# A change to a kernel

A Trainium2 kernel in raw Bass. Each change is traced through the code before it is run; then its result is given, and at the end why.

## The inputs

The reference program's inputs, by name, type and shape:

~~~text
L0_attn_x: float32 [8, 256, 128]
L0_attn_w_qkv: float32 [384, 128]
L0_attn_w_out: float32 [128, 128]
L0_ffn_w_gate_w: float32 [128, 8]
L0_ffn_w_gate_b: float32 [8]
L0_ffn_W1: float32 [8, 128, 32]
L0_ffn_b1: float32 [8, 32]
L0_ffn_W2: float32 [8, 32, 128]
L0_ffn_b2: float32 [8, 128]
L1_attn_w_kv_down: float32 [128, 128]
L1_attn_w_kv_up: float32 [128, 2048]
L1_attn_w_q: float32 [128, 1024]
L1_attn_w_out: float32 [1024, 128]
L1_ffn_w_in: float32 [512, 128]
L1_ffn_w_out: float32 [128, 256]
L1_ffn_w1: float32 [512, 128]
L1_ffn_w2: float32 [8, 128, 256]
L1_ffn_wg: float32 [2, 128]
L1_ffn_we: float32 [8, 128]
L1_ffn_gb: float32 [2]
L1_ffn_eb: float32 [8]
~~~

## The kernel

This version passes the check below. Parts that the changes do not touch are left out, as marked.

~~~python
from contextlib import ExitStack
import concourse.bass as bass
from concourse import mybir
F32 = mybir.dt.float32
F32R = mybir.dt.float32r
BF16 = mybir.dt.bfloat16
ALU = mybir.AluOpType
ACT = mybir.ActivationFunctionType
AX_X = mybir.AxisListType.X
B, S, D = 8, 256, 128
C = S // 128
NT = B * C
LH, LD = 16, 8
E = 8
SUB = 32
K_TOP = S // 2
NH, HD = 16, 64
NP = NH // 2
HID = 256
LN_EPS = 1e-5
EPS = 1e-6
KV = LH * (LD + 1) * LD
CUTS = dict(hid=1024, exp=2048, ffn=256)
CHUNK = sum(CUTS.values()) // NT
PARTS = (slice(0, 2), slice(2, 6), slice(6, NT))
NK = B * NP
# ... lines 27 to 34 stand in the diff
GATE_LINKS = sum(GATE_PARTS)
def build(nc, x_in, wqkv0, wout0, wgate0, bgate0, w1_0, b1_0, w2_0, b2_0, wcut, wgate1, bgate1, wdt_in, wraw_in,
          c_ident, c_identb, c_causal, c_maskneg, c_expand, c_rows, c_desc, out):
    with ExitStack() as ctx:
# ... lines 39 to 42 left out
        X = sb("X", [128, NT, D])
        wqkv = sb("wqkv", [128, 3 * D])
        wo0 = sb("wo0", [128, D])
        wg0 = sb("wg0", [128, E])
# ... lines 47 to 52 left out
        whi, wlo = (sb(n, [128, NT * CHUNK], F32R) for n in ("whi", "wlo"))
# ... lines 54 to 57 left out
        whic, wloc = (w[:, :].rearrange("p (k c) -> p k c", k=NT) for w in (whi, wlo))
        (wh_hi, wh_lo), (we_hi, we_lo), (wf_hi, wf_lo) = (parts[n] for n in ("hid", "exp", "ffn"))
        wdt = sb("wdt", [128, D])
        fold = sb("fold", [128, 1 + NP])
        A_hi, A_lo, N_hi, N_lo = (sb(n, [128, NH * D], F32R) for n in ("A_hi", "A_lo", "N_hi", "N_lo"))
        kvT = sb("kvT", [128, 2, NP, D])
# ... lines 64 to 68 left out
        causal = sb("causal", [128, 128])
# ... lines 70 to 74 left out
        stats = sb("stats", [128, NT, 6])
        mv = sb("mv", [128, NT, 2])
        veps = sb("veps", [128, NT])
        rstd = sb("rstd", [128, NT])
        neghalf = sb("neghalf", [128, NT])
        rstd3 = rstd[:, :, None]
        shift = sb("shift", [128, NT])
        xn = sb("xn", [128, C, D])
# ... lines 83 to 87 left out
        kv = early[:, 0:3 * KV].rearrange("p (n a) -> p n a", n=3)
# ... lines 89 to 95 left out
        gate = sb("gate", [128, NT, E])
        ga, gb_, gc, gd = (sb(f"g{i}", [128, NT, E]) for i in range(4))
        gm = sb("gm", [128, NT, 1])
        gs = sb("gs", [128, NT, 1])
# ... lines 100 to 105 left out
        hs = early[:, 0:B * 2 * S].rearrange("p (b n t) -> p b n t", b=B, n=2)
        hm = mid[:, 0:4 * S].rearrange("p (r n t) -> p r n t", r=2, n=2)
# ... lines 108 to 110 left out
        x1T = sb("x1T", [128, B, S])
        x1n = kvT[:, 1, 0:C, :]
# ... lines 113 to 116 left out
        wq_raw, wo_raw = (wraw[:, n, :].rearrange("p (k a) -> p k a", k=NP) for n in (2, 3))
# ... lines 118 to 128 left out
        acc2 = sums[:, :, 512:768].rearrange("p c (e d) -> p c e d", e=2)
        acc1 = sums[:, :, 768:896]
        PS = ctx.enter_context(nc.psum_tensor("PS", [128, 8, 512], F32))
        PSf = PS[:, :, :].rearrange("p k c -> p (k c)")
# ... lines 133 to 143 stand in the diff
            f_ha f_hb f_th f_th2 f_g f_ghi f_glo f_sh f_ex f_pr f_ad f_s1 f_y f_r1""".split()
        s = {n: sem(n) for n in names}
        apart_regs = []
        def wait_apart(eng, *waits):
# ... lines 148 to 185 left out
        def chunks(eng, stages):
            for p in range(NT + 10):
                for lag, stage in stages:
                    k = p - lag
                    if 0 <= k < NT:
                        stage(k, k % C, k // C)
# ... lines 192 to 195 left out
        def from_(k, n):
            return not isinstance(k, int) or k >= n
        def a_steps(eng, stages, first=-2, last=NK + 12):
            for i in range(first, last):
                for stage in stages:
                    stage(i)
        def next_slot(i):
            b, r = i // NP, i % NP
            if r == NP - 1 and b + 2 < B:
                return "spread", b + 2
            if r == 0 and 0 <= b < B - 1:
                return "outputs", b + 1
            if r == 4 and 0 <= b < B - 1:
                return "turn", b + 1
            if r in (2, 3) and 1 <= b < B:
                return ("turn3", "logits3")[r - 2], b - 1
            return None, None
        def upto(n, most):
            return min(n, most) if isinstance(n, int) else n
        def mm3(pe, dst, w, m, start=True, stop=True, skip=False):
# ... lines 216 to 218 left out
        LG = PS[:, 4, 3 * D:4 * D].rearrange("p (n e) -> p n e", n=NT)
        @block.sync
        def _(sp):
            for n, T in enumerate(PARTS):
                sp.dma_start(X[:, T, :], x_in[:, T, :]).then_inc(s[f"ld_x{n}"], 16)
                if n == 0:
                    for dst, src in ((ident, c_ident), (wqkv, wqkv0)):
                        sp.dma_start(dst[:], src).then_inc(s["ld_w0"], 16)
            for dst, src in ((causal, c_causal), (wo0, wout0), (wg0, wgate0)):
                sp.dma_start(dst[:], src).then_inc(s["ld_wa"], 16)
            for n in range(2):
                sp.dma_start(wstage[:, n, :], wcut[:, n, :]).then_inc(s[f"ld_st{n}"], 16)
            for dst, src in ((bg0, bgate0), (w1a, w1_0), (b1a, b1_0), (w2a, w2_0), (b2a, b2_0),
                             (expand, c_expand), (rows, c_rows), (identb, c_identb), (maskneg, c_maskneg),
                             (desc, c_desc), (wg1, wgate1), (bg1, bgate1)):
                sp.dma_start(dst[:], src).then_inc(s["ld_w1"], 16)
            sp.dma_start(wdt[:], wdt_in).then_inc(s["ld_w2"], 16)
            for n in range(4):
                sp.dma_start(wraw[:, n, :], wraw_in[:, n, :]).then_inc(s["ld_w2"], 16)
# ... lines 238 to 241 left out
            with sp.Fori(0, B) as b:
                sp.wait_ge(s["f_y"], b + 1)
                sp.dma_start(out[:, b, :, :], X[:, :, :].rearrange("p (b c) d -> p b c d", c=C)[:, b, :, :]).then_inc(s["out_done"], 16)
            sp.wait_ge(s["out_done"], 16 * B)
        Xb = X[:, :, :].rearrange("p (b c) d -> p b c d", c=C)
# ... lines 247 to 250 left out
        def made_tiles(i):
            of_n, p0, e = made_part(i)
            pair = ((A_hi, A_lo), (N_hi, N_lo))[of_n]
            return [w[:, :].rearrange("p (k e a) -> p k e a", k=NP, e=2)[:, p0:p0 + 4, e, :] for w in pair]
        @block.gpsimd
        def _(pool):
# ... lines 257 to 261 left out
            pool.memset(neghalf[:], -0.5).then_inc(s["nh"], 1)
            pool.wait_ge(s["nh"], 1)
            def root(stage, n, T=slice(0, C)):
                pool.wait_ge(s[stage + "_va"], n)
                pool.tensor_tensor(rstd[:, T], veps[:, T], neghalf[:, T], ALU.pow).then_inc(s[stage + "_rs"], 1)
            def key_values(k, c, b):
                if c == 0 and from_(k, 4):
                    pool.wait_ge(s["s1_pre"], k - 2)
                if c == 1 and from_(k, 2):
                    pool.wait_ge(s["s1_pre"], k - 1)
                pool.wait_ge(s["s1_vs"], k + 1)
                pool.wait_ge(s["s1_phi"], k + 1)
                slot = kv[:, b % 2, :] if c == 0 else kv[:, 2, :]
                pool.tensor_tensor(slot.rearrange("p (e h d) -> p e h d", e=LD + 1, h=LH),
                                   v9[:, c, :, :][:, :, :, None].broadcast_to([128, LD + 1, LH, LD]),
                                   qk[:, c, D:2 * D].rearrange("p (h d) -> p h d", h=LH)[:, None, :, :].broadcast_to([128, LD + 1, LH, LD]),
                                   ALU.mult).then_inc(s["s1_kv"], 1)
            def cut_low(k, c, b):
# ... lines 280 to 302 stand in the diff
                pool.wait_ge(s["s1_rs2"], 3 * b + 2)
                pool.tensor_tensor(rstd[:, T], veps[:, T], neghalf[:, T], ALU.pow).then_inc(s["s1_rs2"], 1)
                pool.wait_ge(s["s1_rs2"], 3 * b + 3)
                pool.tensor_tensor(shift[:, T], shift[:, T], rstd[:, T], ALU.mult).then_inc(s["s1_sh"], 1)
            chunks(pool, ((7, root1), (2, key_values), (2, cut_low), (2, last_root), (2, fold_out)))
            def made_low(i):
                pool.wait_ge(s["m_32"], i + 1)
                pool.wait_ge(s["m_hi"], i + 1)
                hi, lo = made_tiles(i)
                pool.tensor_tensor(lo, made32[:, i % 2], hi.bitcast(F32), ALU.subtract).then_inc(s["m_lo"], 1)
# ... lines 313 to 316 left out
            pool.memset(b2b, 0.0).then_inc(s["s3_b2"], 1)
            pool.wait_ge(s["s3_b2"], 1)
            pool.tensor_tensor(b2b[0:B * E], b2a[:, None, :].broadcast_to([B * E, B, D]), rows[:, :, None].broadcast_to([B * E, B, D]),
                               ALU.mult).then_inc(s["s3_b2"], 1)
            for i in range(2, 8):
                made_low(i)
            pool.wait_ge(s["m_p"], 8)
            pool.memset(u129[:, :, :, :, D:D + 1], 1.0).then_inc(s["ones"], 1)
            root("s3", 1, slice(C, 2 * C))
            def causal_zeros(i):
                if not 0 <= i < NK:
                    return
                pool.wait_ge(s["a_exp"], i + 1)
                for blk in (pT[:, i % 2, 0:2 * S].rearrange("k (h q) -> k h q", h=2)[:, :, 0:128],
                            pT[:, i % 2, 2 * S:3 * S].rearrange("k (h q) -> k h q", h=2)):
# ... lines 332 to 343 stand in the diff
                    pool.wait_ge(s["f_pr"], 2 * n + 2)
                    pool.tensor_tensor(acc4[:, c], prod[:, c, 0:4, :], prod[:, c, 4:8, :], ALU.add).then_inc(s["f_ad"], 1)
                    pool.wait_ge(s["f_ad"], 2 * n + 1)
                    pool.tensor_tensor(acc2[:, c], acc4[:, c, 0:2, :], acc4[:, c, 2:4, :], ALU.add).then_inc(s["f_ad"], 1)
# ... lines 348 to 350 left out
                    pool.tensor_tensor(acc1[:, c], acc2[:, c, 0, :], acc2[:, c, 1, :], ALU.add).then_inc(s["f_s1"], 1)
# ... lines 352 to 354 left out
        def _(act):
            def turned_output(k, c, b):
                act.wait_ge(s["s1_oT"], k + 1)
                if from_(k, 2):
                    act.wait_ge(s["s1_pr"], k - 1)
                act.copy(oT[:, 128 * c:128 * c + 128], PS[:, 6, 128:256]).then_inc(s["s1_oTs"], 1)
            def turned_tokens(k, c, b):
                act.wait_ge(s["s1_xT"], k + 1)
                if from_(k, 2):
                    act.wait_ge(s["s1_qkv"], k - 1)
                act.copy(xT[:, 128 * c:128 * c + 128], PS[:, 6, 0:128]).then_inc(s["s1_xTs"], 1)
            def exponentials(k, c, b):
                act.wait_ge(s["s1_qkv"], k + 1)
                act.activation(neg[:], PS[:, 7, 0:2 * D], ACT.Relu, scale=-1.0).then_inc(s["s1_rel"], 1)
                if from_(k, 2):
                    act.wait_ge(s["s1_kv"], k - 1)
                act.copy(v9[:, c, 0:LD, :], PS[:, 7, 2 * D:3 * D].rearrange("p (h e) -> p e h", h=LH)).then_inc(s["s1_vs"], 1)
                if from_(k, 2):
                    act.wait_ge(s["s1_phi"], k - 1)
                act.wait_ge(s["s1_rel"], k + 1)
                act.activation(ex[:, c, :], neg[:], ACT.Exp, scale=-1.0).then_inc(s["s1_exp"], 1)
            def cut_high(k, c, b):
                act.wait_ge(s[f"ld_st{c}"], 16 * (b + 1))
                act.copy(whic[:, k, :], wstage[:, c, :]).then_inc(s["w_hi"], 1)
            act.wait_ge(s["ones"], 1)
            act.activation(warm[:], ones[0:1, 0:1], ACT.Exp)
            def keys_values(i):
                act.wait_ge(s["m_kv"], i + 1)
                act.activation(kvT[:, i // 2, 4 * (i % 2):4 * (i % 2) + 4, :], PS[:, KEYS_BANKS[i], :].rearrange("p (k a) -> p k a", k=4),
                               ACT.Copy, scale=1.0 if i // 2 else float(HD) ** -0.5).then_inc(s["m_kvs"], 1)
            def first_keys(k, c, b):
# ... lines 386 to 398 stand in the diff
            def turned1(k, c, b):
                if c == 0:
# ... lines 401 to 407 stand in the diff
                    last = act.activation(hs[:, b, half, :], PS[:, b % 2, S * half:S * half + S], ACT.Gelu, bias=b1a[:, half:half + 1])
                last.then_inc(s["s3_g"], 1)
            def made_high(i):
                act.wait_ge(s["m_p"], i + 1)
                if i >= 2:
                    act.wait_ge(s["m_lo"], i - 1)
                ps = PS[:, 7 - i % 2, :].rearrange("p (k a) -> p k a", k=4)
                act.copy(made32[:, i % 2], ps).then_inc(s["m_32"], 1)
                act.copy(made_tiles(i)[0], ps).then_inc(s["m_hi"], 1)
# ... lines 417 to 428 stand in the diff
            act.activation(warm[:], ones[0:1, 0:1], ACT.Exp)
            def high_tokens(b, bank):
                act.wait_ge(s["s3_xT"], b + 1)
                act.copy(x2_hi[:, b, :], PS[:, bank, 0:S]).then_inc(s["s3_hi"], 1)
            high_tokens(0, 4)
            act.wait_ge(s["ones"], 2)
            def high_queries(i):
# ... lines 436 to 441 left out
                act.copy(q_hi[:, k % RING], PS[:, 0, :].rearrange("p (h t) -> p h t", h=2)).then_inc(s["a_qh"], 1)
# ... lines 443 to 449 left out
            def maxima(i):
# ... lines 451 to 455 left out
                for c in range(C):
                    for h in range(2):
                        row = 32 * (2 * c + h)
                        last = act.copy(q_hi[0:1, k % RING, h, 128 * c:128 * c + 128], PS[row:row + 1, 1, 0:128])
                last.then_inc(s["a_mc"], 1)
            def keep_values(i):
# ... lines 462 to 467 left out
                act.copy(u129[:, g // 2 % RING, g % 2, :, 0:D], PS[:, 7, :].rearrange("p (h d) -> p h d", h=4)).then_inc(s["a_us"], 1)
            def turned3(b):
# ... lines 470 to 472 left out
                act.copy(xT[:], PS[:, 7, 0:S]).then_inc(s["a3_xs"], 1)
                act.copy(x3_hi[:, b, :], PS[:, 7, 0:S]).then_inc(s["a3_hi"], 1)
            def logits3(b):
                act.wait_ge(s["a3_lg"], b + 1)
                lg = PS[:, 7, 0:C * 10].rearrange("p (c e) -> p c e", c=C)
                act.copy(gateb[:, b, :, :], lg[:, :, 2:10])
# ... lines 479 to 484 stand in the diff
                    turned3(b)
                if work == "logits3":
                    logits3(b)
# ... lines 488 to 490 left out
            def tanh(b, par):
                act.wait_ge(s["f_ha"], b + 1)
                if from_(b, 1):
                    act.wait_ge(s["f_g"], b)
                act.activation(th, PS[:, 0:2, :].rearrange("p n (m t) -> p (n m) t", m=2), ACT.Tanh, scale=0.5).then_inc(s["f_th"], 1)
            def hidden_high(b, par):
                act.wait_ge(s["f_g"], b + 1)
                if from_(b, 2):
                    act.wait_ge(s["f_sh"], b - 1)
                act.copy(hT_hi[:, par], hg).then_inc(s["f_ghi"], 1)
# ... lines 501 to 513 left out
            a_steps(act, (high_queries, beginning, exps, slot, maxima, keep_values, gates), first=0, last=NK)
# ... lines 515 to 526 left out
        def _(v):
            def statistics(k):
                return v.bn_stats(stats[:, k, :], X[:, k, :])
            def moments1(part):
                T = PARTS[part]
                v.wait_ge(s[f"ld_x{part}"], 16)
                for k in range(T.start, T.stop):
                    last = statistics(k)
                last.then_inc(s["s1_vec"], 1)
                v.wait_ge(s["s1_vec"], 2 * part + 1)
                for k in range(T.start, T.stop):
                    last = v.bn_aggr(mv[:, k, :], stats[:, k, :])
                last.then_inc(s["s1_vec"], 1)
                v.wait_ge(s["s1_vec"], 2 * part + 2)
                v.tensor_scalar(veps[:, T], mv[:, T, 1], LN_EPS, None, ALU.add).then_inc(s["s1_va"], 1)
            def moments(b, link, start, stage, at=0):
# ... lines 543 to 545 left out
                for c in range(C):
                    last = v.bn_aggr(mv[:, at + c, :], stats[:, at + c, :])
                link(last, start)
                v.tensor_scalar(veps[:, at:at + C], mv[:, at:at + C, 1], LN_EPS, None, ALU.add).then_inc(s[stage + "_va"], 1)
            def normalised(b, stage, n, dst=xn, first=0, at=0):
                v.wait_ge(s[stage + "_rs"], n)
                for c in range(C):
                    last = v.tensor_scalar(dst[:, c, first:], Xb[:, b, c, first:], mv[:, at + c, 0:1], rstd[:, at + c:at + c + 1],
                                           ALU.subtract, ALU.mult)
# ... lines 555 to 567 stand in the diff
                if from_(k, 2):
                    v.wait_ge(s["s1_kv"], k - 1)
                    v.wait_ge(s["s1_mul"], k - 1)
                v.wait_ge(s["s1_exp"], k + 1)
                v.scalar_tensor_tensor(out=qk[:, c, :], in0=PS[:, 7, 0:2 * D], scalar=0.0,
                                       in1=ex[:, c, :], op0=ALU.max, op1=ALU.add).then_inc(s["s1_phi"], 1)
            def times_queries(k, c, b):
                v.wait_ge(s["s1_pre"], k + 1)
                v.tensor_tensor(mul.rearrange("p (g e a) -> p g e a", g=3, e=3),
                                PS[:, 3 * c:3 * c + 3, 0:3 * D].rearrange("p g (e a) -> p g e a", e=3),
                                qk[:, c, 0:D][:, None, None, :].broadcast_to([128, 3, 3, D]), ALU.mult).then_inc(s["s1_mul"], 1)
            def sums(k, c, b):
                v.wait_ge(s["s1_mul"], k + 1)
                v.tensor_reduce(den0[:], mul[:, D * LD:].rearrange("p (n d) -> p n d", d=LD), AX_X, ALU.add).then_inc(s["s1_den"], 1)
                v.tensor_reduce(PS[:, 3 * c, 3 * D:4 * D], mul[:, 0:D * LD].rearrange("p (n d) -> p n d", d=LD), AX_X,
                                ALU.add).then_inc(s["s1_num"], 1)
# ... lines 584 to 586 left out
            def attention(k, c, b):
# ... lines 588 to 593 left out
                v.tensor_tensor(o0[:, c, :].rearrange("p (h e) -> p e h", h=LH),
                                PS[:, 3 * c, 3 * D:4 * D].rearrange("p (e h) -> p e h", e=LD),
                                den0[:][:, None, :].broadcast_to([128, LD, LH]), ALU.mult).then_inc(s["s1_o"], 1)
            def residual1(k, c, b):
                v.wait_ge(s["s1_pr"], k + 1)
                v.tensor_tensor(X[:, k, :], X[:, k, :], PS[:, 6, 2 * D:3 * D], ALU.add).then_inc(s["s1_res"], 1)
            def statistics1(k, c, b):
                v.wait_ge(s["s1_res"], k + 1)
                statistics(k).then_inc(s["s1_stat"], 1)
# ... lines 603 to 610 stand in the diff
            wideE = [128, NT, E]
            def over(t):
                return t[:].broadcast_to(wideE)
            descb = desc[:, None, :].broadcast_to(wideE)
            link(v.tensor_tensor(gate[:], LG, bg0[:, None, :].broadcast_to(wideE), ALU.add))
            link(v.tensor_reduce(gm[:], gate[:], AX_X, ALU.max))
            v.tensor_tensor(ga[:], gate[:], over(gm), ALU.subtract).then_inc(s["s2_d"], 1)
            v.wait_ge(s["s2_d"], 1)
            link(v.scalar_tensor_tensor(out=gc[:], in0=ga[:], scalar=0.0, in1=descb, op0=ALU.is_equal, op1=ALU.mult))
            link(v.tensor_reduce(gs[:], gc[:], AX_X, ALU.max))
            link(v.tensor_tensor(gc[:], gc[:], over(gs), ALU.is_equal))
            link(v.scalar_tensor_tensor(out=gd[:], in0=gc[:], scalar=-1e30, in1=ga[:], op0=ALU.mult, op1=ALU.add))
            link(v.tensor_reduce(gm[:], gd[:], AX_X, ALU.max))
            link(v.tensor_tensor(gd[:], gd[:], over(gm), ALU.is_equal))
            link(v.tensor_tensor(gd[:], gd[:], descb, ALU.mult))
# ... lines 626 to 628 left out
            v.tensor_reduce(gs[:], gb_[:], AX_X, ALU.add)
            link(v.tensor_tensor(gc[:], gc[:], gd[:], ALU.add))
            v.reciprocal(gs[:], gs[:])
            link(v.tensor_tensor(gate[:], gb_[:], gc[:], ALU.mult))
            link(v.tensor_tensor(gate[:], gate[:], over(gs), ALU.mult))
            link(v.tensor_reduce(dsum[:], gate[:].rearrange("p (b c) e -> p (c e) b", c=C), AX_X, ALU.add))
            link(v.tensor_scalar(dsum[:], dsum[:], EPS, None, ALU.add))
            link(v.reciprocal(dsum[:], dsum[:]))
            for c in range(C):
                v.scalar_tensor_tensor(out=route[:, c], in0=gate[:].rearrange("p (b c) e -> p c b e", c=C)[:, c], scalar=float(B),
                                       in1=dsum[:, None, E * c:E * c + E].broadcast_to([128, B, E]),
                                       op0=ALU.mult, op1=ALU.mult).then_inc(s["s2_rt"], 1)
            v.wait_ge(s["s2_rT"], 1)
            link(v.tensor_copy(rank[0][:], PS[0:B * E, 2, 0:S]))
            for r in range(K_TOP // 8):
                link(v.max(top8[:], rank[r % 2][:]))
                link(v.match_replace(rank[(r + 1) % 2][:], top8[:], rank[r % 2][:], -1.0))
            v.tensor_scalar(selb[:], rank[(K_TOP // 8) % 2][:], 0.0, None, ALU.is_lt)
# ... lines 647 to 654 stand in the diff
                v.wait_ge(s["s3_o"], b + 1)
                v.tensor_tensor(Xb[:, b, :, :], Xb[:, b, :, :], PS[:, bank, 0:S].rearrange("p (c d) -> p c d", c=C), ALU.add).then_inc(s["s3_res"], 1)
            def moments_s3(b):
                v.wait_ge(s["s3_res"], b + 1)
                link, count = chain(v, "s3_vec")
                moments(b, link, b * 2, "s3", C)
            def apply_s3(b):
                if b >= 1:
                    v.wait_ge(s["s3_xT"], b)
                normalised(b, "s3", b + 1, xn2, 1, C).then_inc(s["s3_xn"], 1)
            def low_tokens(b, bank):
                v.wait_ge(s["s3_hi"], b + 1)
                v.tensor_tensor(x2_lo[:, b, :], PS[:, bank, 0:S], x2_hi[:, b, :].bitcast(F32), ALU.subtract).then_inc(s["s3_lo"], 1)
            choose(0, 3)
# ... lines 669 to 672 left out
            def low_queries(i):
# ... lines 674 to 677 left out
                v.tensor_tensor(q_lo[:, k % RING], PS[:, 0, :].rearrange("p (h t) -> p h t", h=2), q_hi[:, k % RING].bitcast(F32),
                                ALU.subtract).then_inc(s["a_ql"], 1)
# ... lines 680 to 689 left out
            def add_heads(i):
# ... lines 691 to 693 left out
                b = k // NP
# ... lines 695 to 699 left out
                for h in range(2):
                    for c in range(C):
                        last = v.scalar_tensor_tensor(out=Xb[:, b, c, :], in0=Y[:, h, c, 0:D], scalar=rden[:, k % 2, h, c, :],
                                                      in1=Xb[:, b, c, :], op0=ALU.mult, op1=ALU.add)
# ... lines 704 to 707 left out
            def moments3(b):
                link, count = chain(v, "a3_vec")
                v.wait_ge(s["a_yn"], NP * (b + 1))
# ... lines 711 to 713 left out
                    v.wait_ge(s["a3_xT"], b)
                normalised(b, "a3", b + 1).then_inc(s["a3_xn"], 1)
            def low3(b):
                v.wait_ge(s["a3_hi"], b + 1)
# ... lines 718 to 724 stand in the diff
                if work == "turn":
                    low_tokens(b, 7)
                if work == "turn3":
                    low3(b)
            def layers(i):
                b, r = i // NP, i % NP
# ... lines 731 to 739 left out
            def hidden(b, par):
                v.wait_ge(s["f_th"], b + 1)
                v.scalar_tensor_tensor(out=th, in0=th, scalar=1.0, in1=a_ps, op0=ALU.add, op1=ALU.mult).then_inc(s["f_th2"], 1)
            def hidden_gated(b, par):
                v.wait_ge(s["f_hb"], b + 1)
                if from_(b, 1):
                    v.wait_ge(s["f_ghi"], b)
                v.wait_ge(s["f_th2"], b + 1)
                v.scalar_tensor_tensor(out=hg, in0=th, scalar=0.5, in1=b_ps, op0=ALU.mult, op1=ALU.mult).then_inc(s["f_g"], 1)
            def hidden_low(b, par):
                v.wait_ge(s["f_ghi"], b + 1)
                v.tensor_tensor(hT_lo[:, par], hg, hT_hi[:, par].bitcast(F32), ALU.subtract).then_inc(s["f_glo"], 1)
            def gate_part(n, part):
                T = GATE[n]
                nt = T.stop - T.start
                link, count = chain(v, "s5g_vec", n * GATE_LINKS + sum(GATE_PARTS[:part]))
                lg, groups, x, y, top, total = gate[:, T, :], gc[:, T, :], gb_[:, T, :], gd[:, T, :], gm[:, T, :], gs[:, T, :]
                less = ga[:, T, :]
                by_group = "p n (g e) -> p n g e"
                def over(a, *shape):
                    return a.broadcast_to([128, nt, *shape])
                def first_max(vals, onehot):
                    link(v.tensor_reduce(top, vals, AX_X, ALU.max))
                    link(v.tensor_tensor(less, vals, over(top, E), ALU.is_equal))
                    link(v.tensor_tensor(less, less, over(desc[:, None, :], E), ALU.mult))
                    link(v.tensor_reduce(total, less, AX_X, ALU.max))
                    link(v.tensor_tensor(onehot, less, over(total, E), ALU.is_equal))
                if part == 0:
# ... lines 768 to 771 left out
                    v.tensor_tensor(less[:, :, 0:2], groups[:, :, 0:2], over(top, 2), ALU.subtract).then_inc(s["s5g_d"], 1)
# ... lines 773 to 816 left out
            def weigh(b, c, n):
# ... lines 818 to 821 left out
                v.tensor_tensor(prod[:, c, 4 * n:4 * n + 4, :], PS[:, EXPERT_BANKS[2 * c + n], :].rearrange("p (m d) -> p m d", m=4),
                                gateb[:, b, c, 4 * n:4 * n + 4][:, :, None].broadcast_to([128, 4, D]), ALU.mult).then_inc(s["f_pr"], 1)
            def final(b):
                v.wait_ge(s["f_s1"], C * b + C)
                v.wait_ge(s["f_sh"], b + 1)
                v.tensor_tensor(Xb[:, b, :, :], Xb[:, b, :, :], PS[:, 6, 0:S].rearrange("p (c d) -> p c d", c=C), ALU.add).then_inc(s["f_r1"], 1)
                v.wait_ge(s["f_r1"], b + 1)
                v.tensor_tensor(Xb[:, b, :, :], Xb[:, b, :, :], acc1, ALU.add).then_inc(s["f_y"], 1)
            for b in range(B):
# ... lines 831 to 846 left out
                for part in {1: (0,), 2: (1, 2), 3: (3, 4, 5)}.get(b, ()):
                    if part == 0:
                        v.wait_ge(s["a3_lgs"], B)
                    gate_part(1, part)
            final(B - 1)
        @block.tensor
        def _(pe):
# ... lines 854 to 857 left out
            def turn_output(k, c, b):
                pe.wait_ge(s["s1_o"], k + 1)
                if k >= 1:
                    pe.wait_ge(s["s1_res"], k)
                if k + 3 < NT:
                    pe.wait_ge(s["s1_xTs"], k + 4)
                if k >= 1:
# ... lines 865 to 871 stand in the diff
                    pe.wait_ge(s["s1_oTs"], k - 4)
                    pe.wait_ge(s["s1_res"], k - 4)
                pe.transpose(PS[:, 6, 0:128], xn[:, c, :], ident[:]).then_inc(s["s1_xT"], 1)
            def project1(k, c, b):
                pe.wait_ge(s["s1_xTs"], k + 1)
                if k >= 1:
                    pe.wait_ge(s["s1_phi"], k)
                pe.matmul(PS[:, 7, 0:3 * D], xT[:, 128 * c:128 * c + 128], wqkv[:], start=True, stop=True).then_inc(s["s1_qkv"], 1)
            def project_output(k, c, b):
                pe.wait_ge(s["s1_oTs"], k + 1)
# ... lines 882 to 908 stand in the diff
                for _ in range(count):
                    pe.matmul(PS[:, bank, 0:128], ones[:], ones[:], start=True, stop=True)
            pe.wait_ge(s["ones"], 1)
            keep_awake(5, AWAKE)
            pe.wait_ge(s["ld_w0"], 16 * 2)
# ... lines 914 to 937 stand in the diff
                    last = pe.matmul(PS[:, KEYS_BANKS[i], 128 * t:128 * t + 128], w[:, o:o + 128], wdt[:], start=True, stop=True)
                last.then_inc(s["m_kv"], 1)
# ... lines 940 to 952 stand in the diff
                for half in range(2):
                    last = pe.matmul(PS[:, b % 2, S * half:S * half + S], w1a[:, half, :], x1T[:, b, :], start=True, stop=True)
                last.then_inc(s["s3_h"], 1)
            def multiplied(i):
                pe.wait_ge(s["m_kvs"], 2 if i < 2 else 4)
                if i >= 2:
                    pe.wait_ge(s["m_hi"], i - 1)
                of_n, p0, e = made_part(i)
                h = slice(HD * e, HD * e + HD)
                for t in range(4):
                    w, m = (kvT[h, 1, p0 + t, :], wo_raw[h, p0 + t, :]) if of_n else (wq_raw[h, p0 + t, :], kvT[h, 0, p0 + t, :])
                    last = pe.matmul(PS[:, 7 - e, 128 * t:128 * t + 128], w, m, start=True, stop=True)
                last.then_inc(s["m_p"], 1)
# ... lines 966 to 985 stand in the diff
            def spread(b, bank):
                for half in range(2):
                    last = pe.matmul(PS[:, bank, S * half:S * half + S], expand[:, b, 128 * half:128 * half + 128], selb[:], start=True, stop=True)
                last.then_inc(s["s3_m"], 1)
            def outputs0(b, bank):
                pe.wait_ge(s["s3_hm"], b + 1)
                for c in range(C):
                    t = slice(128 * c, 128 * c + 128)
                    for half in range(2):
                        pe.matmul(PS[:, bank, t], hm[:, b % 2, half, t], w2a[:, half, :], start=(half == 0), stop=False)
                    last = pe.matmul(PS[:, bank, t], self32[:, t], b2b[:, b, :], start=False, stop=True)
                last.then_inc(s["s3_o"], 1)
            def turn_s3(b, bank):
                pe.wait_ge(s["s3_xn"], b + 1)
                transposes(bank, xn2, "s3_xT")
            spread(0, 3)
            outputs0(0, 5)
            keep_awake(3, 10)
            turn_s3(0, 4)
            pe.wait_ge(s["s3_lo"], 1)
            pe.wait_ge(s["m_lo"], 8)
            def project(i):
# ... lines 1008 to 1010 left out
                b, p = k // NP, k % NP
                if k >= 1:
                    pe.wait_ge(s["a_ql"], k)
                if p == 0:
                    pe.wait_ge(s["s3_hi"], b + 1)
                    pe.wait_ge(s["s3_lo"], b + 1)
                for h in range(2):
                    w = slice(D * (2 * p + h), D * (2 * p + h) + D)
                    last = mm3(pe, PS[:, 0, S * h:S * h + S], (A_hi[:, w], A_lo[:, w]), (x2_hi[:, b, :], x2_lo[:, b, :]))
                last.then_inc(s["a_q"], 1)
            def scores(i):
# ... lines 1022 to 1024 left out
                b, r = k // NP, k % RING
# ... lines 1026 to 1028 left out
                for bank, c in ((1, 1), (2, 0)):
# ... lines 1030 to 1033 left out
                    last = pe.matmul(PS[:, bank, 0:2 * keys].rearrange("p (h t) -> p h t", h=2)[:, :, 128 * c:128 * c + 128], identb[:],
                                     maskneg[:, None, :].broadcast_to([128, 2, 128]), start=False, stop=True, skip_group_check=True)
# ... lines 1036 to 1043 left out
            def scores_t(i):
                if not 0 <= i < NK:
                    return
                b, r = i // NP, i % RING
# ... lines 1048 to 1051 left out
                for c in range(C):
                    t = slice(128 * c, 128 * c + 128)
                    dst = PS[:, 3 + c, 0:2 * (S - 128 * c)].rearrange("p (h t) -> p h t", h=2)
                    last = mm3(pe, dst, (x2_hi[:, b, t], x2_lo[:, b, t]), (q_hi[:, r, :, 128 * c:S], q_lo[:, r, :, 128 * c:S]))
                last.then_inc(s["a_st"], 1)
            def attend(i):
# ... lines 1058 to 1060 left out
                b, p = k // NP, k % NP
                pe.wait_ge(s["a_msk"], k + 1)
                pe.wait_ge(s["a_us"], NP * b + 2 * (p // 2) + 2)
# ... lines 1064 to 1072 left out
            def values(i):
                g = i + 2
                if not 0 <= g < NK:
                    return
                b, c, j = g // NP, g % 2, g % NP // 2
# ... lines 1078 to 1084 stand in the diff
                mm3(pe, PS[:, 7, :], (x2_hi[:, b, t], x2_lo[:, b, t]), (N_hi[:, w], N_lo[:, w])).then_inc(s["a_u"], 1)
            def turn3(b):
                pe.wait_ge(s["a3_xn"], b + 1)
                transposes(7, xn, "a3_xT")
# ... lines 1089 to 1095 left out
            def slot(i):
                work, b = next_slot(i)
                if work is None:
                    return
                pe.wait_ge(s["a_us"], min(i + 2, NK))
                if work == "spread":
                    spread(b, 7)
                if work == "outputs":
                    outputs0(b, 7)
                if work == "turn":
                    turn_s3(b, 7)
                if work == "turn3":
                    turn3(b)
                if work == "logits3":
# ... lines 1110 to 1141 left out
            def outputs(b, par):
# ... lines 1143 to 1223 left out
~~~

## The check

Each version is built for the chip and then run in the instruction-level simulator with its race detector on. The run must end, and the outputs must be finite and agree with the reference within bounds. A version can fail by a data race, a semaphore race, a deadlock, NaN or inf, wrong values, a read of memory that it has not written, or a refusal by the build. The simulator fills memory that was never written with NaN and refuses most reads of bytes that still belong to an earlier tile. The race detector takes semaphore waits and drains, with what follows from them, as order. Queue order serves between TensorE's matmuls and transposes, except in the row-tile case below; on another engine it does not order a compute instruction's write after an earlier compute instruction's read, whatever the distance. It also counts as data races, when nothing orders them, two engines on one PSUM bank and 32-partition quadrant, reads included; two matmuls from different row tiles of one tiling mode into one bank and quadrant; and two Pool instructions in which different Q7 cores both read or both write the same 16 partitions, the cores being counted from each operand's start partition. A wait on an engine's compute instruction covers its earlier compute instructions. Most reads of SBUF or PSUM bytes last written under another tensor's name are refused, padding included.

## Change 1, to the kernel above

~~~diff
--- before.py
+++ after.py
@@ -27,8 +27,8 @@
 UW = D + 1
 RING = 4
 EXPERT_BANKS = (4, 5, 7, 4)
-KEYS_BANKS = (7, 5, 7, 6)
-AWAKE = 16
+KEYS_BANKS = (7, 5, 3, 5)
+AWAKE = 9
 GATE = (slice(0, C * (B - 2)), slice(C * (B - 2), NT))
 GATE_STEP = NP * (B - 2) + 4
 GATE_PARTS = (4, 6, 2, 5, 6, 7)
@@ -133,11 +133,11 @@
         Y = PS[:, 5:7, 0:C * UW].rearrange("p h (c d) -> p h c d", c=C)
         block = ctx.enter_context(nc.Block())
         names = """ld_x0 ld_x1 ld_x2 ld_w0 ld_wa ld_w1 ld_w2 ld_st0 ld_st1 ones w_split w_hi out_done
-            s1_va s1_rs s3_va s3_rs s3_res nh s1_xn s1_xn1 s1_xT s1_xTs s1_qkv s1_rel s1_exp s1_vs s1_phi s1_kv s1_pre s1_mul
+            s1_va s1_rs s3_va s3_rs s3_res nh s1_ms s1_sn s1_xn s1_xna s1_xn1 s1_x15 s1_va15 s1_rs15 s1_xT s1_xTs s1_qkv s1_rel s1_exp s1_vs s1_phi s1_kv s1_pre s1_mul
             s1_den s1_num s1_o s1_oT s1_oTs s1_pr s1_res s1_stat s1_mv s1_rs2 s1_sh s1_x1T s1_x1s s1_lg s1_vec
             s2_vec s2_d s2_e s2_rt s2_rT s2_sel
-            s3_b2 s3_h s3_g s3_m s3_hm s3_o s3_xn s3_xT s3_hi s3_lo s3_vec
-            m_fold m_kv m_kvs m_p m_32 m_hi m_lo
+            s3_b2 s3_h s3_g s3_m s3_ms s3_hm s3_o s3_xn s3_xT s3_hi s3_lo s3_vec
+            m_fc m_fold m_kv m_kvs m_p m_32 m_hi m_lo
             a_q a_qh a_ql a_s a_max a_mT a_mc a_st a_exp a_msk a_y a_rec a_half a_yn a_u a_us
             a3_va a3_rs a3_vec a3_xn a3_xT a3_hi a3_xs a3_lo a3_lg a3_lgs
             s5g_vec s5g_d s5g_e
@@ -280,23 +280,37 @@
                 pool.wait_ge(s["w_hi"], k + 1)
                 pool.tensor_tensor(wloc[:, k, :], wstage[:, c, :], whic[:, k, :].bitcast(F32), ALU.subtract).then_inc(s["w_split"], 1)
             def fold_out(k, c, b):
-                if k != NT // 2:
-                    return
-                pool.wait_ge(s["ld_w2"], 16 * 5)
-                pool.tensor_copy(fold[:, 0:1], wdt[:, 0:1])
-                pool.tensor_copy(fold[:, 1:], wq_raw[:, :, 0]).then_inc(s["m_fold"], 1)
-                pool.wait_ge(s["m_fold"], 1)
-                pool.tensor_tensor(wdt[:], wdt[:], fold[:, 0:1].broadcast_to([128, D]), ALU.subtract)
-                pool.tensor_tensor(wq_raw, wq_raw, fold[:, 1:, None].broadcast_to([128, NP, D]), ALU.subtract).then_inc(s["m_fold"], 1)
+                if k == 6:
+                    pool.wait_ge(s["ld_w2"], 16 * 5)
+                    pool.tensor_copy(fold[:, 0:1], wdt[:, 0:1])
+                    pool.tensor_copy(fold[:, 1:], wq_raw[:, :, 0]).then_inc(s["m_fc"], 1)
+                    pool.wait_ge(s["m_fc"], 1)
+                    pool.tensor_tensor(wdt[:], wdt[:], fold[:, 0:1].broadcast_to([128, D]), ALU.subtract).then_inc(s["m_fold"], 1)
+                if k in (8, 10, 12, 14):
+                    p = slice(k - 8, k - 6)
+                    pool.wait_ge(s["m_fc"], 1)
+                    pool.tensor_tensor(wq_raw[:, p], wq_raw[:, p], fold[:, 1 + p.start:1 + p.stop, None].broadcast_to([128, 2, D]),
+                                       ALU.subtract).then_inc(s["m_fold"], 1)
+            def shift0(part):
+                T = PARTS[part]
+                pool.tensor_scalar(shift[:, T], mv[:, T, 0], -1.0, None, ALU.mult).then_inc(s["s1_ms"], 1)
+                pool.wait_ge(s["s1_ms"], part)
+                pool.wait_ge(s["s1_rs"], part + 1)
+                pool.tensor_tensor(shift[:, T], shift[:, T], rstd[:, T], ALU.mult).then_inc(s["s1_sn"], 1)
             def last_root(k, c, b):
                 if k == 1:
                     root("s1", len(PARTS), PARTS[-1])
+                    shift0(len(PARTS) - 1)
             for part, T in enumerate(PARTS[:-1]):
                 root("s1", 1 + part, T)
+            shift0(1)
             def root1(k, c, b):
-                if c == 0:
-                    return
-                T = slice(k - 1, k + 1)
+                if k == NT - 1:
+                    pool.wait_ge(s["s1_va15"], 1)
+                    pool.tensor_tensor(rstd[:, k:], veps[:, k:], neghalf[:, k:], ALU.pow).then_inc(s["s1_rs15"], 1)
+                if k == NT - 1 or c == 0 and k < NT - 2:
+                    return
+                T = slice(k - c, k + 1)
                 pool.wait_ge(s["s1_mv"], k + 1)
                 pool.tensor_scalar(veps[:, T], mv[:, T, 1], LN_EPS, None, ALU.add).then_inc(s["s1_rs2"], 1)
                 pool.tensor_scalar(shift[:, T], mv[:, T, 0], -1.0, None, ALU.mult).then_inc(s["s1_rs2"], 1)
@@ -332,12 +346,18 @@
                     last = pool.affine_select(out=blk, in_=blk, compare_op=ALU.is_ge, fill=0.0, base=0,
                                               pattern=[[0, 2], [1, 128]], channel_multiplier=-1)
                 last.then_inc(s["a_msk"], 1)
+            def choose(i):
+                work, b = next_slot(i)
+                if work == "spread" and b >= 2:
+                    pool.wait_ge(s["s3_ms"], b - 1)
+                    pool.wait_ge(s["s3_g"], b + 1)
+                    pool.tensor_tensor(hm[:, b % 2], hm[:, b % 2], hs[:, b], ALU.mult).then_inc(s["s3_hm"], 1)
             def root3(i):
                 if i % NP == 0 and 0 < i <= NK:
                     root("a3", i // NP)
                 if i % NP == 2 and i // NP < B - 1:
                     root("s3", i // NP + 2, slice(C, 2 * C))
-            a_steps(pool, (causal_zeros, root3))
+            a_steps(pool, (causal_zeros, choose, root3))
             def add_experts(b):
                 for c in range(C):
                     n = C * b + c
@@ -386,13 +406,21 @@
                 if k == NT - 1:
                     keys_values(0)
                     keys_values(1)
+            def apply1a(k, c, b):
+                if k < 2:
+                    return
+                for part, T in enumerate(PARTS):
+                    if k == T.start:
+                        act.wait_ge(s["s1_sn"], part)
+                act.wait_ge(s["s1_xT"], k - 1)
+                act.activation(xn[:, c, :], X[:, k, :], ACT.Identity, bias=shift[:, k:k + 1], scale=rstd[:, k:k + 1]).then_inc(s["s1_xna"], 1)
             def apply1b(k, c, b):
-                if c == 0:
+                if k == NT - 1 or c == 0 and k < NT - 2:
                     return
                 act.wait_ge(s["s1_sh"], b + 1)
                 if b >= 1:
                     act.wait_ge(s["s1_x1T"], b)
-                for j in range(C):
+                for j in range(c + 1):
                     n = C * b + j
                     last = act.activation(x1n[:, j, :], X[:, n, :], ACT.Identity, bias=shift[:, n:n + 1], scale=rstd[:, n:n + 1])
                 last.then_inc(s["s1_xn1"], 1)
@@ -401,7 +429,8 @@
                     return
                 act.wait_ge(s["s1_x1T"], b + 1)
                 act.copy(x1T[:, b, :].rearrange("p (c t) -> p c t", c=C), PS[:, 1:3, 3 * D:4 * D]).then_inc(s["s1_x1s"], 1)
-            chunks(act, ((8, apply1b), (1, turned_tokens), (5, turned_output), (9, turned1), (1, exponentials), (2, cut_high), (5, first_keys)))
+            chunks(act, ((1, turned_tokens), (5, turned_output), (9, turned1), (0, apply1a), (1, exponentials), (8, apply1b), (2, cut_high),
+                         (7, first_keys)))
             def gelu(b):
                 act.wait_ge(s["s3_h"], b + 1)
                 for half in range(2):
@@ -417,12 +446,12 @@
             act.wait_ge(s["ld_w1"], 16 * 12)
             act.wait_ge(s["s2_d"], 1)
             act.activation(gb_[:], ga[:], ACT.Exp).then_inc(s["s2_e"], 1)
+            keys_values(2)
+            keys_values(3)
             made_high(0)
             made_high(1)
             gelu(0)
             gelu(1)
-            keys_values(2)
-            keys_values(3)
             for i in range(2, 8):
                 gelu(i)
                 made_high(i)
@@ -479,6 +508,10 @@
                 act.copy(gcb[:, b, :, 0:2], lg[:, :, 0:2]).then_inc(s["a3_lgs"], 1)
             def slot(i):
                 work, b = next_slot(i)
+                if work == "spread" and b >= 2:
+                    act.wait_ge(s["s3_m"], b + 1)
+                    act.wait_ge(s["s3_o"], b - 1)
+                    act.copy(hm[:, b % 2], PS[:, 7, :].rearrange("p (n t) -> p n t", n=2)).then_inc(s["s3_ms"], 1)
                 if work == "turn":
                     high_tokens(b, 7)
                 if work == "turn3":
@@ -555,13 +588,11 @@
                 return last
             moments1(0)
             def apply1(k, c, b):
-                for part, T in enumerate(PARTS):
-                    if k == T.start:
-                        v.wait_ge(s["s1_rs"], 1 + part)
-                if from_(k, 2):
-                    v.wait_ge(s["s1_xT"], k - 1)
-                v.tensor_scalar(xn[:, c, :], X[:, k, :], mv[:, k, 0:1], rstd3[:, k, :],
-                                ALU.subtract, ALU.mult).then_inc(s["s1_xn"], 1)
+                if k == 0:
+                    v.wait_ge(s["s1_rs"], 1)
+                if k < 2:
+                    v.tensor_scalar(xn[:, c, :], X[:, k, :], mv[:, k, 0:1], rstd3[:, k, :],
+                                    ALU.subtract, ALU.mult).then_inc(s["s1_xn"], 1)
                 if k in (1, 3):
                     moments1(1 + k // 2)
             def features(k, c, b):
@@ -603,8 +634,15 @@
             def aggregate1(k, c, b):
                 v.wait_ge(s["s1_stat"], k + 1)
                 v.bn_aggr(mv[:, k, :], stats[:, k, :]).then_inc(s["s1_mv"], 1)
+            def last_tokens(k, c, b):
+                if k == NT - 1:
+                    v.wait_ge(s["s1_mv"], NT)
+                    v.tensor_scalar(veps[:, k:], mv[:, k:, 1], LN_EPS, None, ALU.add).then_inc(s["s1_va15"], 1)
+                    v.wait_ge(s["s1_rs15"], 1)
+                    v.wait_ge(s["s1_x1T"], B - 1)
+                    v.tensor_scalar(x1n[:, c, :], X[:, k, :], mv[:, k, 0:1], rstd3[:, k, :], ALU.subtract, ALU.mult).then_inc(s["s1_x15"], 1)
             chunks(v, ((4, times_queries), (4, sums), (6, statistics1), (0, apply1), (4, guard), (6, aggregate1), (2, features), (4, attention),
-                       (5, residual1)))
+                       (5, residual1), (6, last_tokens)))
             link, _ = chain(v, "s2_vec")
             v.wait_ge(s["s1_lg"], B)
             v.wait_ge(s["ld_w1"], 16 * 12)
@@ -647,8 +685,6 @@
             v.tensor_scalar(self32[0:B * E], rank[(K_TOP // 8) % 2][:], 0.0, None, ALU.is_lt).then_inc(s["s2_sel"], 1)
             def choose(b, bank):
                 v.wait_ge(s["s3_g"], b + 1)
-                if b >= 2:
-                    v.wait_ge(s["s3_o"], b - 1)
                 v.wait_ge(s["s3_m"], b + 1)
                 v.tensor_tensor(hm[:, b % 2], PS[:, bank, :].rearrange("p (n t) -> p n t", n=2), hs[:, b], ALU.mult).then_inc(s["s3_hm"], 1)
             def residual_s3(b, bank):
@@ -718,7 +754,7 @@
                 v.tensor_tensor(x3_lo[:, b, :], PS[:, 7, 0:S], x3_hi[:, b, :].bitcast(F32), ALU.subtract).then_inc(s["a3_lo"], 1)
             def slot(i):
                 work, b = next_slot(i)
-                if work == "spread":
+                if work == "spread" and b < 2:
                     choose(b, 7)
                 if work == "outputs":
                     residual_s3(b, 7)
@@ -865,7 +901,7 @@
                     pe.wait_ge(s["s1_oTs"], k)
                 pe.transpose(PS[:, 6, 128:256], o0[:, c, :], ident[:]).then_inc(s["s1_oT"], 1)
             def turn_tokens(k, c, b):
-                pe.wait_ge(s["s1_xn"], k + 1)
+                pe.wait_ge(s["s1_xn"] if k < 2 else s["s1_xna"], k + 1 if k < 2 else k - 1)
                 if k >= 1:
                     pe.wait_ge(s["s1_xTs"], k)
                 if k >= 5:
@@ -882,27 +918,33 @@
                 if k + 4 < NT:
                     pe.wait_ge(s["s1_xTs"], k + 5)
                 pe.matmul(PS[:, 6, 2 * D:3 * D], oT[:, 128 * c:128 * c + 128], wo0[:], start=True, stop=True).then_inc(s["s1_pr"], 1)
+            def sums_of(k, c, b, g):
+                w, dst = slice(3 * D * g, 3 * D * g + 3 * D), PS[:, 3 * c + g, 0:3 * D]
+                if c == 0:
+                    return pe.matmul(dst, causal[:], kv[:, b % 2, w], start=True, stop=True)
+                return pe.matmul(dst, causal[:], kv[:, 2, w], start=False, stop=True, skip_group_check=True)
             def states(k, c, b):
                 pe.wait_ge(s["s1_kv"], k + 1)
                 if k == 0:
                     pe.wait_ge(s["ld_wa"], 16 * 3)
                 if k >= 2:
-                    pe.wait_ge(s["s1_o"], k - 1)
+                    pe.wait_ge(s["s1_mul"], k - 1)
                 if c == 0 and k >= 8:
                     pe.wait_ge(s["s1_x1s"], k // 2 - 3)
-                for g in range(3):
-                    w, dst = slice(3 * D * g, 3 * D * g + 3 * D), PS[:, 3 * c + g, 0:3 * D]
-                    if c == 0:
-                        last = pe.matmul(dst, causal[:], kv[:, b % 2, w], start=True, stop=True)
-                    else:
-                        last = pe.matmul(dst, causal[:], kv[:, 2, w], start=False, stop=True, skip_group_check=True)
-                last.then_inc(s["s1_pre"], 1)
+                sums_of(k, c, b, 1)
+                sums_of(k, c, b, 2)
+            def states0(k, c, b):
+                if k >= 2:
+                    pe.wait_ge(s["s1_o"], k - 1)
+                sums_of(k, c, b, 0).then_inc(s["s1_pre"], 1)
             def carry(k, c, b):
                 if c == 1:
                     pe.wait_ge(s["s1_kv"], k)
                     if k >= 2:
-                        pe.wait_ge(s["s1_o"], k - 1)
-                    for g in range(3):
+                        pe.wait_ge(s["s1_mul"], k - 1)
+                    for g in (1, 2, 0):
+                        if g == 0 and k >= 2:
+                            pe.wait_ge(s["s1_o"], k - 1)
                         pe.matmul(PS[:, 3 * c + g, 0:3 * D], ones[:], kv[:, b % 2, 3 * D * g:3 * D * g + 3 * D],
                                   start=True, stop=False, skip_group_check=True)
             def keep_awake(bank, count):
@@ -914,24 +956,31 @@
             def turn1(k, c, b):
                 if c == 0:
                     return
+                if b == B - 1:
+                    logits1((b - 1,))
+                    keep_awake(0, 6)
                 pe.wait_ge(s["s1_xn1"], b + 1)
                 pe.wait_ge(s["s1_mul"], min(2 * b + 7, NT))
                 if b >= 1:
                     pe.wait_ge(s["s1_x1s"], b)
                 for j in range(C):
+                    if C * b + j == NT - 1:
+                        pe.wait_ge(s["s1_x15"], 1)
                     last = pe.transpose(PS[:, 1 + j, 3 * D:4 * D], x1n[:, j, :], ident[:])
                 last.then_inc(s["s1_x1T"], 1)
-            def logits1(k, c, b):
-                if c == 0:
-                    return
-                pe.wait_ge(s["s1_x1s"], b + 1)
-                pe.wait_ge(s["s1_mul"], min(2 * b + 8, NT))
-                for j in range(C):
-                    last = pe.matmul(LG[:, C * b + j, :], x1T[:, b, 128 * j:128 * j + 128], wg0[:], start=True, stop=True)
-                last.then_inc(s["s1_lg"], 1)
+            def logits1(bs):
+                pe.wait_ge(s["s1_mul"], NT)
+                for b in bs:
+                    pe.wait_ge(s["s1_x1s"], b + 1)
+                    for j in range(C):
+                        last = pe.matmul(LG[:, C * b + j, :], x1T[:, b, 128 * j:128 * j + 128], wg0[:], start=True, stop=True)
+                    last.then_inc(s["s1_lg"], 1)
+            def last_logits(k, c, b):
+                if k == NT - 1:
+                    logits1(range(4))
             def keys_values(i):
-                if i >= 2:
-                    pe.wait_ge(s["m_hi"], i - 1)
+                if i == 3:
+                    pe.wait_ge(s["m_kvs"], 2)
                 w = (wk_raw, wv_raw)[i // 2]
                 for t in range(4):
                     o = 128 * (4 * (i % 2) + t)
@@ -940,13 +989,18 @@
             def first_keys(k, c, b):
                 if k == NT - 1:
                     pe.wait_ge(s["ld_w2"], 16 * 5)
-                    pe.wait_ge(s["m_fold"], 2)
+                    pe.wait_ge(s["m_fold"], 5)
                     pe.wait_ge(s["s1_phi"], NT)
                     keys_values(0)
                     pe.wait_ge(s["s1_mul"], NT)
                     keys_values(1)
-            chunks(pe, ((5, turn_output), (1, turn_tokens), (3, states), (9, turn1), (5, project_output), (1, project1), (10, logits1), (2, carry),
-                        (4, first_keys)))
+            def project_last(k, c, b):
+                if k == NT - 1:
+                    logits1(range(4, B - 2))
+                    pe.wait_ge(s["s1_o"], NT)
+                    keys_values(2)
+            chunks(pe, ((5, turn_output), (1, turn_tokens), (3, states), (5, project_output), (3, states0), (9, turn1), (1, project1), (2, carry),
+                        (4, first_keys), (4, last_logits), (5, project_last)))
             def hidden0(b):
                 if b >= 2:
                     pe.wait_ge(s["s3_g"], b - 1)
@@ -966,20 +1020,21 @@
             pe.wait_ge(s["ld_w1"], 16 * 12)
             pe.wait_ge(s["s1_oTs"], NT)
             pe.wait_ge(s["s1_res"], NT)
-            pe.wait_ge(s["s1_o"], NT)
+            logits1((B - 1,))
             multiplied(0)
+            keys_values(3)
             multiplied(1)
             hidden0(0)
             hidden0(1)
+            keep_awake(2, 8)
             for c in range(C):
                 pe.wait_ge(s["s2_rt"], c + 1)
                 last = pe.transpose(PS[0:B * E, 2, 128 * c:128 * c + 128], route[:, c, :, :].rearrange("p b e -> p (b e)"), ident[:])
             last.then_inc(s["s2_rT"], 1)
-            keys_values(2)
-            keys_values(3)
             for i in range(2, 8):
                 hidden0(i)
                 multiplied(i)
+            keep_awake(5, 12)
             pe.wait_ge(s["w_split"], NT)
             pe.wait_ge(s["s3_b2"], 2)
             pe.wait_ge(s["s2_sel"], 1)
@@ -1078,7 +1133,9 @@
                 if g >= 1:
                     pe.wait_ge(s["a_us"], g)
                 work, n = next_slot(i)
-                for name in {"spread": ("s3_hm",), "outputs": ("s3_res",), "turn": ("s3_hi", "s3_lo"),
+                if work == "spread" and n >= 2:
+                    pe.wait_ge(s["s3_ms"], n - 1)
+                for name in {"spread": ("s3_hm",) if n == 1 else (), "outputs": ("s3_res",), "turn": ("s3_hi", "s3_lo"),
                              "turn3": ("a3_xs", "a3_hi", "a3_lo"), "logits3": ("a3_lgs",), None: ()}[work]:
                     pe.wait_ge(s[name], n + 1)
                 t, w = slice(128 * c, 128 * c + 128), slice(512 * j, 512 * j + 512)
~~~

### Trace

1. Hunks in order.
 - Constants: `KEYS_BANKS` (7,5,3,5), `AWAKE` 9.
 - Names: eight new semaphores.
 - Pool: `fold_out` in five pieces (`m_fc`, `m_fold` up to 5), `shift0`, `root1` with chunks 14 and 15 split, and `choose` on `hm`.
 - Act: `apply1a` fills `xn` for k>=2, `apply1b` stops at chunk 14, stages are reordered, keys 2/3 come before `made_high`, and bank 7 is copied to `hm`.
 - DVE: `apply1` for k<2, `last_tokens` writes `x1n[:, 1]`, `choose` only for b<2.
 - PE: `states` split into `states`/`states0`, `carry` order, `logits1` batches, `project_last`, extra `keep_awake`, `values` waits.

2. Fold. k=6 copies both columns; `m_fc` 1 is waited on before wdt is changed. k=8,10,12,14 give p = 0:2, 2:4, 4:6, 6:8, with fold columns 1:3 to 7:9 and shape [128,2,D]. `m_fold` totals 1+4 = 5 and PE waits for 5. All increments are Pool's. Closed.

3. First normalisation. `shift0(1)`: `s1_ms` 1, wait 1, `s1_rs` >= 2, then `s1_sn` 1. `last_root` gives `s1_ms` 2, `s1_rs` 3, `s1_sn` 2. Act waits for `s1_sn` 1 at k=2 and 2 at k=6. The mv it reads is covered by `s1_va`, which `root` waited for, and X by the `ld_x` wait before that. `-mean*rstd` as bias with scale rstd is the same value as before.
 Is `xn[:, c]` overwritten early? Act waits `s1_xT` k-1, so chunk k-2 has been transposed; at k=2 that also orders the DVE write. PE waits `s1_xna` k-1, which is 1 for k=2 and 14 for k=15. Can Pool hang on part 1? DVE's `moments1(1)` follows `apply1(1)` at p=1 and needs only `s1_rs` 1 of Pool. No.

4. Second normalisation at the end. Odd k up to 13 takes `slice(k-1, k+1)`. k=14 takes 14:15, with `s1_rs2` at 22..24 for b=7; `s1_sh` reaches 8. k=15 only runs the pow after `s1_va15`. Does any old reader of rstd 14/15 or mv remain? `s1_mv` k+1 descends from residual, projection and the transpose that waited `s1_xna`, so `apply1a` has finished. Act's last `apply1b` is k=14 with range(1), j=0, `s1_xn1` 8. DVE writes `x1n[:, 1]` after `s1_x1T` 7, so the old contents have been read; PE waits `s1_x15`.
 Deadlock? DVE reaches `last_tokens` at p=21 with nothing left after it in the loop. Pool's k=15 root is at p=22 and PE's b=6 turn at p=22; their DVE needs (p<=21) come before `last_tokens` waits for either, `s1_va15` being raised in it ahead of those waits. Closed.

5. Stage order across engines. Bank 6: does PE's `turn_tokens` write while Act reads oT? At step p PE issues turn_output p-5, then turn_tokens p-1. Act still issues `turned_tokens` first, which waits for that second transpose, and only then `turned_output`. The old separation holds. PE project_output then waits `s1_oTs` and `s1_xTs` of the same p, which Act issues before `turned1` and `apply1a`. `turned1` at p needs PE turn1 at p, which needs `s1_xn1` from Act at p-1 and mul of chunk p-4, fed by `states0` at p-1. No cycle.

6. `states` split. Banks 3c+1 and 3c+2 are read only by `times_queries` and, for columns 384:512 of 1 and 2, by Act's x1T copy. The waits are `s1_mul` k-1 (chunk k-2) and `s1_x1s` k//2-3, which is 1 at k=8. Bank 3c also holds the numerators, so `states0` and the g=0 carry wait `s1_o` k-1. `s1_pre` is on `states0`, the last of the three sums, so `times_queries` sees all. Pool's kv reuse by `s1_pre` k-2 covers the earlier carry and sums in PE order; the Trainium skill's TensorE page has MATMULs complete in program order.
 Does a start=True between carry and states clear a group? turn1 hits banks 1 and 2, whose groups are single matmuls; logits in bank 4 now wait `s1_mul` NT and follow states(15). The hazard named on the Trainium skill's PSUM page does not arise.

7. Logits. Batches: b 0..3 at p=19, 4 and 5 at p=20, 6 at p=24, 7 after the loop: eight increments of `s1_lg`, as DVE waits. At p=20 turn1 for b=5 (k=11) precedes `project_last` in the stage tuple, so `s1_x1s` 6 can be met. At p=24 `s1_x1s` 7 comes from Act at p=22. Bank 4 has no other reader after `s1_mul` NT until DVE's LG read.

8. Key banks. keys 0 in bank 7 waits `s1_phi` NT; keys 1 in bank 5 `s1_mul` NT; keys 2 in bank 3 `s1_o` NT, after the last numerators. keys 3 reuses bank 5 after `m_kvs` 2. `keep_awake(0, 6)` follows `s1_o` NT. `keep_awake(2, 8)` follows `s1_x1s` 8. `keep_awake(5, 12)` follows multiplied(2)'s `m_kvs` 4, as does `spread(0, 3)` in bank 3.
 Does Act's keys 2 write destroy x1n, which is `kvT[:, 1, 0:C, :]`? Act issues it after `turned1` for b=7, which waits `s1_x1T` 8; that also orders DVE's write. multiplied(0) and (1) wait `m_kvs` 2, and keys 3 on PE waits on no later Act work, so Act's new order keys 2, keys 3, made_high cannot cycle. The rest of `made_part` is left out.

9. `hm` through Act and Pool. next_slot(7) is ("spread", 2). Act: `s3_m` 3, `s3_o` 1, then bank 7 to hm[:, 0], `s3_ms` 1. Pool: `s3_ms` 1, `s3_g` 3, multiply in place, `s3_hm` 3. The operands are SBUF only, so Pool's lack of PSUM access is respected. PE's values(7) waits `s3_ms` 1 before writing bank 7 again, and outputs at i=8 waits `s3_hm` 3. At b=3, `s3_o` 2 frees hm[:, 1]. The last trip is i=47, b=7.
 b=1 occurs at i=-1, before Act's loop starts at 0, and DVE still handles it.

10. Is `s3_hm` a semaphore race, now that DVE and Pool both raise it? DVE gives 1 and 2. Pool's third follows `s3_ms` 1, which needs `s3_m` 3 from PE's spread(2) at i=7; PE had already waited `s3_hm` 2 in values(-1). So all earlier increments and waits precede it.

11. Hang around Pool's `choose`? It follows causal_zeros(7), which waits `a_exp` 8. PE's slot(8) waits for Pool. Scores_t(7) belongs to PE step 7, and Act's exps stand before slot in its step. The exps body and PE's stage tuple are left out, so this distance is not fully confirmed, but nothing printed forms a cycle. Act's slot(7) waits on PE slot(7), which needs `a_us` 9, given by keep_values at i=6 if that body keeps the lag seen in `values`.

12. Forecast. No fault found. The riskiest new access is Act's overwrite of x1n by keys 2 beside DVE's new x1n write; `act.wait_ge(s["s1_x1T"], b + 1)` at b=7 closes it. What remains is the unprinted attention stage order on PE and the left-out bodies on Act. A pass is expected.

Verdict before the run: it passes the check (chance of passing: 83 in 100).

### Result

The version passed the check. It also gave the right result on a Trainium2 chip.

## Why change 1 passed

A near version failed with a data race:

~~~text
PsumBankConflict: PSUM bank conflict (core 0): PE WRITE(PS) and the earlier Activation READ(PS) both use PSUM bank 3, partitions 0-31, and nothing orders them: the earlier instruction is Activation instruction #138 and engine PE is only synchronized with Activation instructions through #136.
Prior Instruction I-1005 : ACT Activation wait:S[m_kv]>=3 out=[dt.float32@kvT_set+1024:[[2048, 128], [1, 512]]] in=[dt.float32@PS_set+1536:[[4096, 128], [1, 512]], 0, 1, 0] func=ActivationFunctionType.Copy  update:S[m_kvs]++1
[cut]
~~~

From that version to this one:

~~~diff
--- before.py
+++ after.py
@@ -1027,5 +1027,5 @@
             hidden0(0)
             hidden0(1)
-            keep_awake(3, 8)
+            keep_awake(2, 8)
             for c in range(C):
                 pe.wait_ge(s["s2_rt"], c + 1)
~~~

`keep_awake(2, 8)` is where it could most easily have broken. It writes `PS[:, 2, 0:128]` while Activation is still handling keys. Bank 2's last Activation reader is the copy from `PS[:, 1:3, 3 * D:4 * D]`. PE has just run `logits1((B - 1,))`, whose `pe.wait_ge(s["s1_x1s"], b + 1)` is 8 there and covers that copy; its `s1_mul` NT covers the DVE reads.

The near version differs only in `keep_awake(3, 8)`. `KEYS_BANKS = (7, 5, 3, 5)` puts keys 2 in bank 3, and the message's prior instruction is that copy: `wait:S[m_kv]>=3`, input at element 1536, which is bank 3, update of `m_kvs`.

Up to that point PE has waited only for `m_kvs` 2, in `multiplied(0)`, `keys_values(3)` and `multiplied(1)`; the third increment is not waited for. The message says PE is ordered through Activation #136 while the reader is #138; #136 is likely the last x1T copy. `multiplied(2)` waits for `m_kvs` 4, and `spread(0, 3)` and `keep_awake(5, 12)` come after it.

The rule is stated by the check and the message: two engines on one bank and quadrant need an order, reads included. The Trainium skill's PSUM page says the hardware raises an error for such an overlap.

The trace in hindsight. The forecast was right. Step 8 decided it: `keep_awake(2, 8)` follows `s1_x1s` 8, and bank 3 is next written after `m_kvs` 4. It closed the real risk in one clause, while step 12 ranked the `x1n` overwrite as riskier; the near run failed at the bank instead.

Step 6 is false in "are read only by `times_queries` and": DVE also reads bank 4 as `LG` and bank 2 in `rank[0]`, and Activation reads keys 1 and 3 from bank 5. All come after the last `states`, so the close stands.

Step 11 rested on left-out exps and `keep_values` bodies and on an assumed lag; the pass settles that no hang occurs there.

To carry over. When filler matmuls are added or keys move to another PSUM bank, find that bank's last access, read or write, on each other engine and the PE wait, with its number, that covers it; a wait for `m_kvs` 2 does not cover the third copy.
